# A change to a kernel

A Trainium2 kernel in Tile for eight cores. Each change is traced through the code before it is run; then its result is given, and at the end why.

## The inputs

From the reference program:

~~~python
kernel_name = 'mk_flamingo_gated_d1_seqx_r8_e7659c'
~~~

The reference program's inputs, by name, type and shape, before any split over the cores:

~~~text
x: bfloat16 [8, 256, 128]
ctx_1024: bfloat16 [8, 1601, 128]
mask_SxS2_fk0: bfloat16 [256, 1601]
g_xattn: bfloat16 [1]
g_ffn: bfloat16 [1]
L0_xattn_Wq: bfloat16 [128, 128]
L0_xattn_bq: bfloat16 [128]
L0_xattn_Wk: bfloat16 [128, 128]
L0_xattn_bk: bfloat16 [128]
L0_xattn_Wv: bfloat16 [128, 128]
L0_xattn_bv: bfloat16 [128]
L0_xattn_Wo: bfloat16 [128, 128]
L0_xattn_bo: bfloat16 [128]
L0_ffn_W_fc: bfloat16 [512, 128]
L0_ffn_b_fc: bfloat16 [512]
L0_ffn_A_fc: bfloat16 [16, 128]
L0_ffn_B_fc: bfloat16 [512, 16]
L0_ffn_W_proj: bfloat16 [128, 512]
L0_ffn_b_proj: bfloat16 [128]
L0_ffn_A_proj: bfloat16 [16, 512]
L0_ffn_B_proj: bfloat16 [128, 16]
~~~

## The kernel

This version passes the check below.

~~~python
import ml_dtypes
import numpy as np
import concourse.bass as bass
import concourse.tile as tile
from concourse import mybir
from concourse.libnrt import ArmIdentity, fabric_of
F32 = mybir.dt.float32
BF16 = mybir.dt.bfloat16
ALU = mybir.AluOpType
ACTF = mybir.ActivationFunctionType
AX = mybir.AxisListType
ET = mybir.EngineType
PSUM = bass.MemoryType.PSUM
CORES = ("core_a", "core_b", "hbm")
P = 128
S = 256
D = 128
H = 16
HD = 8
S2 = 1601
W = 400
K0 = S2 - W
NT = 3
DEAD = -1e8
LEFT = W - NT * P
SP2 = S2 + 1
EARLY = 1280
KT = (S2 + P - 1) // P
FF = 512
R = 16
MAGIC = 12582912.0
EPS = 1e-5
ARMS = 512
NODE = 128
SCALE = HD ** -0.5
LNS = 60 * float(np.log(2.0))
def input_shard_spec():
    return {"x": (CORES, None, None), "ctx_1024": (CORES, None, None)}
def to_rank_zero(arm):
    rank = arm.logical % 8
    node = int(arm) // NODE
    zero = next(a.pa for a in (ArmIdentity(k, n=ARMS) for k in range(node * NODE, (node + 1) * NODE))
                if a.logical == arm.logical - rank)
    me = arm.pa
    mask = fabric_of("TRN2").get_dma_mask(me.rid, int(me.se_id), zero.rid, int(zero.se_id))
    return rank, zero, mask
def kernel(tc, ins, outs):
    nc = tc.nc
    x = ins["x"]
    ctx = ins["ctx_1024"]
    mask = ins["mask_SxS2_fk0"]
    out = outs[0]
    pp = np.arange(P)
    tab = np.zeros((P, H * LEFT + 64), np.float32)
    tab[:, 0:H * LEFT] = np.repeat(pp[:, None] // HD == np.arange(H)[None, :], LEFT, axis=1)
    tab[:, H * LEFT:] = np.repeat(pp[:, None] // LEFT == np.arange(8)[None, :], HD, axis=1)
    table = nc.inline_tensor(tab.astype(ml_dtypes.bfloat16))
    indt = nc.inline_tensor(((pp[:, None] // HD) % 4 == np.arange(4)[None, :]).astype(np.float32))
    with (
        tc.sbuf_pool(name="const", bufs=1) as cp,
        tc.sbuf_pool(name="work", bufs=1) as wp,
        tc.sbuf_pool(name="attn", bufs=6) as ap_,
        tc.tile_pool(name="ps", bufs=2, space=PSUM) as ps,
        tc.tile_pool(name="pm", bufs=2, space=PSUM) as pm,
        tc.tile_pool(name="acc", bufs=1, space=PSUM) as accp,
        tc.manual_schedule(engines={ET.PE, ET.Activation, ET.DVE, ET.Pool, ET.SP}),
    ):
        def big(dtype=F32):
            n = 1024 if dtype == F32 else 2048
            return ps.tile([P, n], dtype, tag="S", name="S")
        def small(dtype=F32):
            n = 512 if dtype == F32 else 1024
            return pm.tile([P, n], dtype, tag="m", name="m")
        def mat(name, src, eng, shape=(P, D)):
            t = wp.tile(list(shape), BF16, name=name)
            eng.dma_start(out=t[:], in_=src)
            return t
        x_sb = mat("x_sb", x[0, :, :].rearrange("(p t) d -> p t d", t=2), nc.sync, (P, 2, D))
        Wq = mat("Wq", ins["L0_xattn_Wq"][:, :], nc.sync)
        nc.scalar.preload_act_table_set("natural_log_exp_and_others")
        cw = mat("cw", ctx[0, K0:S2, :].rearrange("(p t) d -> p t d", t=5), nc.sync, (80, 5, D))
        Wk = mat("Wk", ins["L0_xattn_Wk"][:, :], nc.sync)
        bqr = wp.tile([P, D], BF16, name="bqr")
        nc.vector.memset(bqr[:].bitcast(F32), 0.0)
        nc.sync.dma_start(out=bqr[0:1, :], in_=ins["L0_xattn_bq"][:].unsqueeze(0))
        wrow = mat("wrow", mask[0:1, K0:S2], nc.sync, (1, W))
        gates = wp.tile([P, 2], BF16, name="gates")
        nc.sync.dma_start(out=gates[:, 0:1], in_=ins["g_xattn"][:].unsqueeze(0).to_broadcast([P, 1]))
        nc.sync.dma_start(out=gates[:, 1:2], in_=ins["g_ffn"][:].unsqueeze(0).to_broadcast([P, 1]))
        WW = wp.tile([P, 2, FF], BF16, name="WW")
        nc.sync.dma_start(out=WW[:, 0, :].rearrange("p (c d) -> p c d", c=4),
                          in_=ins["L0_ffn_W_fc"][:, :].rearrange("(c p) d -> p c d", p=P))
        nc.sync.dma_start(out=WW[:, 1, :], in_=ins["L0_ffn_W_proj"][:, :])
        Bf = mat("Bf", ins["L0_ffn_B_fc"][:, :].rearrange("(c p) r -> p c r", p=P), nc.sync, (P, 4, R))
        Bp = mat("Bp", ins["L0_ffn_B_proj"][:, :], nc.sync, (P, R))
        bv = mat("bv", ins["L0_xattn_bv"][:].unsqueeze(1), nc.sync, (D, 1))
        Wo = mat("Wo", ins["L0_xattn_Wo"][:, :], nc.sync)
        Af = mat("Af", ins["L0_ffn_A_fc"][:, :], nc.sync, (R, D))
        Ap = mat("Ap", ins["L0_ffn_A_proj"][:, :], nc.sync, (R, FF))
        bk = mat("bk", ins["L0_xattn_bk"][:].unsqueeze(1), nc.sync, (D, 1))
        bq = mat("bq", ins["L0_xattn_bq"][:].unsqueeze(1), nc.sync, (D, 1))
        bo = mat("bo", ins["L0_xattn_bo"][:].unsqueeze(1), nc.sync, (D, 1))
        bp = mat("bp", ins["L0_ffn_b_proj"][:].unsqueeze(0), nc.sync, (1, D))
        bf = wp.tile([P, FF], BF16, name="bf")
        nc.vector.memset(bf[:].bitcast(F32), 0.0)
        nc.sync.dma_start(out=bf[0:1, :], in_=ins["L0_ffn_b_fc"][:].unsqueeze(0))
        M3 = wp.tile([P, 3, SP2], BF16, name="M3")
        nc.vector.memset(M3[:, :, S2:], 0.0)
        nc.sync.dma_start(out=M3[:, 0:2, 0:S2], in_=mask[:, :].rearrange("(p t) k -> p t k", t=2))
        nc.sync.dma_start(out=M3[0:P - 1, 2, 0:S2], in_=mask[:, :].rearrange("(p t) k -> p t k", t=2)[1:P, 0, :])
        nc.sync.dma_start(out=M3[P - 1:P, 2, 0:S2], in_=mask[S - 1:S, :])
        cd = mat("cd", ctx[0, 0:EARLY, :].rearrange("(p t) d -> p t d", p=P), nc.sync, (P, EARLY // P, D))
        win = wp.tile([100, 4], BF16, name="win")
        nc.sync.dma_start(out=win[:], in_=mask[0, K0:S2].rearrange("(p t) -> p t", t=4))
        dead = wp.tile([120, 11], BF16, name="dead")
        nc.sync.dma_start(out=dead[:], in_=bass.AP(mask.tensor if hasattr(mask, "tensor") else mask, 0, [[10, 120], [1, 11]]))
        ident = cp.tile([P, P], BF16, name="ident")
        nc.gpsimd.memset(ident[:], 0.0)
        nc.gpsimd.affine_select(out=ident[:], in_=ident[:], compare_op=ALU.not_equal, fill=1.0, base=0,
                                pattern=[[-1, P]], channel_multiplier=1)
        ind = cp.tile([P, 4], F32, name="ind")
        nc.gpsimd.dma_start(out=ind[:], in_=indt[:, :])
        Wv = mat("Wv", ins["L0_xattn_Wv"][:, :], nc.gpsimd)
        ct = cp.tile([P, tab.shape[1]], BF16, name="ct")
        nc.gpsimd.dma_start(out=ct[:], in_=table[:, :])
        bm1 = ct[:, 0:H * LEFT].rearrange("p (h k) -> p h k", h=H)
        bm2f = ct[:, H * LEFT:]
        zz = cp.tile([P, S], BF16, name="zz")
        nc.vector.memset(zz[:].bitcast(F32), 0.0)
        ones = cp.tile([P, S], BF16, name="ones")
        nc.vector.memset(ones[:], 1.0)
        many = cp.tile([P, P], BF16, name="many")
        nc.gpsimd.memset(many[:], 2.0 ** 20)
        epst = cp.tile([P, 1], F32, name="epst")
        nc.vector.memset(epst[:], EPS)
        ones2 = cp.tile([2, P], BF16, name="ones2")
        nc.vector.memset(ones2[:], 1.0)
        onesv = cp.tile([P, 4, HD], BF16, name="onesv")
        nc.vector.memset(onesv[:], 1.0)
        Vb, Ob = [], []
        for t in range(NT):
            v = cp.tile([P, 4, 160], BF16, name=f"Vb{t}")
            nc.gpsimd.memset(v[:].rearrange("p g c -> p (g c)").bitcast(F32), 0.0)
            Vb.append(v)
            o = cp.tile([P, 160], BF16, name=f"Ob{t}")
            nc.gpsimd.memset(o[:].bitcast(F32), 0.0)
            Ob.append(o)
        identf = cp.tile([P, P], F32, name="identf")
        nc.vector.tensor_copy(identf[:], ident[:])
        CI = cp.tile([P, 2, D], BF16, name="CI")
        nc.vector.tensor_scalar(CI[:, 0, :], ident[:], -1.0 / D, None, op0=ALU.add)
        nc.vector.tensor_copy(CI[:, 1, :], ident[:])
        roots = [float(np.sqrt(EPS * (D + t))) for t in range(2)]
        part = float(np.float32(roots[0] / P).astype(ml_dtypes.bfloat16))
        epsc = cp.tile([P, 2], BF16, name="epsc")
        nc.vector.memset(epsc[:], part)
        for t in range(2):
            nc.vector.memset(epsc[0:1, t:t + 1], roots[t] - (P - 1) * part)
        mhalf = cp.tile([P, 1], F32, name="mhalf")
        nc.vector.memset(mhalf[:], -0.5)
        limits = cp.tile([P, 9], F32, name="limits")
        for i, v in enumerate((1e30, LNS, LNS, 1e5, 1e30, 1e30, 0.0, 0.0, 0.0)):
            nc.vector.memset(limits[:, i:i + 1], v)
        good = wp.tile([P, 25 + 9], BF16, name="good")
        nc.gpsimd.memset(good[:], 1.0)
        every = [wp.tile([P, n, 2, D], BF16, name=f"every{n}") for n in (3, 4)]
        accV = accp.tile([P, 512], F32, name="accV")
        accS = accp.tile([P, 512], F32, name="accS")
        def warm(n, o, acc=False, cols=S):
            for i in range(n):
                nc.tensor.matmul(o[:, 0:cols], zz[:, 0:P], zz[:, 0:cols], start=not acc, stop=not acc)
        heat = big()
        warm(6, heat)
        warm(1, heat, cols=P)
        xps, cps, side = small(BF16), small(BF16), big()
        xraw = wp.tile([P, S], BF16, name="xraw")
        for t, o in enumerate((xps[:, 0:P], cps[:, 768:768 + P])):
            nc.tensor.transpose(o, x_sb[:, t, :], ident[:])
            nc.scalar.copy(xraw[:, t * P:(t + 1) * P], o)
        st = wp.tile([P, 2, 6], F32, name="st1")
        mvv = wp.tile([P, 2, 2], F32, name="mvv1")
        rs = wp.tile([P, 2, 1], F32, name="rs1")
        for t in range(2):
            nc.vector.bn_stats(st[:, t, :], x_sb[:, t, :])
        for t in range(2):
            nc.vector.bn_aggr(mvv[:, t, :], st[:, t, :])
        nc.scalar.activation(rs[:], mvv[:, :, 1:2], ACTF.Ln, bias=epst[:])
        nc.scalar.activation(rs[:], rs[:], ACTF.Exp, scale=-0.5)
        warm(1, heat, cols=P)
        nc.tensor.matmul(accV[:, 0:D], ones[:, 0:P], Wq[:], start=True, stop=True)
        warm(1, heat, cols=P)
        wsum = wp.tile([P, D], F32, name="wsum")
        nc.vector.tensor_scalar(wsum[:], accV[:, 0:D], -1.0, None, op0=ALU.mult)
        qx = [accS[:, 0:P], side[:, 0:P]]
        qc = [wp.tile([P, D], F32, name=f"qc{t}") for t in range(2)]
        qn = [wp.tile([P, D], BF16, name=f"qn{t}") for t in range(2)]
        for t in range(2):
            nc.tensor.matmul(qx[t], xraw[:, t * P:(t + 1) * P], Wq[:], start=True, stop=True)
            nc.vector.scalar_tensor_tensor(qc[t][:], wsum[:], mvv[:, t, 0:1], qx[t], op0=ALU.mult, op1=ALU.add)
        qps = [accS[:, P:2 * P], side[:, 512:512 + P]]
        cT = wp.tile([P, W], BF16, name="cT")
        for t in range(5):
            o = cps[:, t * 80:(t + 1) * 80] if t < 2 else xps[:, (t - 2) * 80:(t - 1) * 80]
            nc.tensor.transpose(o, cw[:, t, :], ident[0:80, 0:80])
            if t == 1:
                nc.scalar.copy(cT[:, 0:160], cps[:, 0:160])
        nc.scalar.activation(qn[0][:], qc[0][:], ACTF.Copy, scale=rs[:, 0, :])
        nc.vector.tensor_scalar(qn[1][:], qc[1][:], rs[:, 1, :], None, op0=ALU.mult)
        kps = [accV[:, 0:P], cps[:, 512:512 + 2 * P].bitcast(F32)]
        warm(2, heat, cols=P)
        nc.tensor.matmul(qps[0], bqr[:], ones[:, 0:P], start=True, stop=False)
        for o in kps:
            nc.tensor.matmul(o, Wk[:], cT[:, 0:P], start=True, stop=True)
        nc.tensor.matmul(qps[1], bqr[:], ones[:, 0:P], start=True, stop=False)
        for t in range(2):
            nc.tensor.matmul(qps[t], qn[t][:], ident[:], start=False, stop=True)
        kpad = wp.tile([P, 4, W], BF16, name="kpad")
        kT = wp.tile([P, W], BF16, name="kT")
        nc.scalar.activation(kpad[:, 0, 0:P], kps[0], ACTF.Copy, scale=ind[:, 0:1])
        nc.vector.tensor_scalar(kpad[:, 1, 0:P], kps[1], ind[:, 1:2], None, op0=ALU.mult)
        qs = wp.tile([P, S], BF16, name="qs")
        nc.vector.tensor_copy(qs[:, 0:P], qps[0])
        nc.scalar.copy(qs[:, P:S], qps[1])
        nc.vector.tensor_copy(cT[:, 160:W], xps[:, 0:W - 160])
        for j in range(2, 4):
            nc.vector.tensor_scalar(kpad[:, j, 0:P], kps[1], ind[:, j:j + 1], None, op0=ALU.mult)
        def keypad(eng, j):
            eng.tensor_scalar(kpad[:, j, P:W], kT[:, P:W], ind[:, j:j + 1], None, op0=ALU.mult)
        wT = wp.tile([1, W], BF16, name="wT")
        nc.gpsimd.tensor_copy(wT[:].rearrange("o (t p) -> o t p", t=5), wrow[:].rearrange("o (p t) -> o t p", t=5))
        wl = wp.tile([1, 8, LEFT], BF16, name="wl")
        nc.gpsimd.tensor_copy(wl[:], wT[:, NT * P:W].unsqueeze(1).to_broadcast([1, 8, LEFT]))
        cTl = wp.tile([P, 8, LEFT], BF16, name="cTl")
        nc.gpsimd.tensor_copy(cTl[:], cT[:, NT * P:W].unsqueeze(1).to_broadcast([P, 8, LEFT]))
        for e in every:
            nc.gpsimd.memset(e[:].rearrange("p r t d -> p (r t d)").bitcast(F32), 0.0)
        def scores(t, jp, hf):
            s = big()
            for jj in range(2):
                for gi in range(2):
                    r0 = 32 * (2 * hf + gi)
                    nc.tensor.matmul(s[:, gi * 512 + jj * S:gi * 512 + (jj + 1) * S],
                                     kpad[r0:r0 + 32, 2 * jp + jj, t * P:(t + 1) * P], qs[r0:r0 + 32, :],
                                     start=True, stop=True)
            a = ap_.tile([P, 4, S], BF16, name="a")
            nc.scalar.activation(a[:].rearrange("p j q -> p (j q)"), s[:], ACTF.Exp, scale=SCALE)
            return a
        def values(t, jp, aa):
            for jj in range(2):
                j = 2 * jp + jj
                first = t == 0 and j == 0
                for g in range(4):
                    nc.tensor.matmul(accS[32 * g:32 * g + 32, 0:S], Ob[t][:, j * 32:j * 32 + 32],
                                     aa[g // 2][:, (g % 2) * 2 + jj, :], start=first, stop=False,
                                     tile_position=(0, 32 * g))
                for g in range(4):
                    nc.tensor.matmul(accV[32 * g:32 * g + 32, 0:S], Vb[t][:, g, j * 32:j * 32 + 32],
                                     aa[g // 2][:, (g % 2) * 2 + jj, :], start=first, stop=False,
                                     tile_position=(0, 32 * g))
        def scores_left():
            s = big()
            for hf in range(2):
                r0 = 64 * hf
                nc.tensor.matmul(s[:, hf * 512:hf * 512 + S], kblk[r0:r0 + 64, :, :].rearrange("p h k -> p (h k)"),
                                 qs[r0:r0 + 64, :], start=True, stop=True)
            a = ap_.tile([P, 4, S], BF16, name="a")
            nc.scalar.activation(a[:, 0:2, :], s[:].rearrange("p (a q) -> p a q", a=2)[:, :, 0:S], ACTF.Exp,
                                 scale=SCALE)
            return a
        def values_left(a):
            for g in range(4):
                nc.tensor.matmul(accS[32 * g:32 * g + 32, 0:S], OL[:, (g % 2) * 32:(g % 2) * 32 + 32], a[:, g // 2, :],
                                 start=False, stop=True, tile_position=(0, 32 * g))
            for g in range(4):
                nc.tensor.matmul(accV[32 * g:32 * g + 32, 0:S], VL[:, g // 2, (g % 2) * 32:(g % 2) * 32 + 32],
                                 a[:, g // 2, :], start=False, stop=True, tile_position=(0, 32 * g))
        pairs = [(t, jp) for t in range(NT) for jp in range(2)]
        A = {}
        def sc_(i):
            t, jp = pairs[i // 2]
            A[i] = scores(t, jp, i % 2)
        def va_(p):
            values(*pairs[p], (A[2 * p], A[2 * p + 1]))
        tg1 = wp.tile([P, 2], F32, name="tg1")
        nc.scalar.activation(tg1[:], gates[:], ACTF.Exp, scale=-2.0)
        wkp = heat[:, 512:512 + NT + 1]
        warm(2, heat, cols=P)
        for t in range(NT + 1):
            l = wT[:, t * P:(t + 1) * P] if t < NT else wl[:].rearrange("p a b -> p (a b)")
            nc.tensor.matmul(wkp[:, t:t + 1], l, ones[0:1, 0:1], start=True, stop=True)
        wk = wp.tile([P, NT + 1], F32, name="wk")
        nc.scalar.activation(wk[:], wkp, ACTF.Exp)
        sc_(0)
        sc_(1)
        nc.tensor.matmul(accV[:, P:W], Wk[:], cT[:, P:W], start=True, stop=True)
        vps = small()
        for t in range(NT):
            nc.tensor.matmul(vps[:, t * P:(t + 1) * P], cT[:, t * P:(t + 1) * P], Wv[:], start=True, stop=True)
        nc.tensor.matmul(vps[:, NT * P:(NT + 1) * P], cTl[:].rearrange("p a b -> p (a b)"), Wv[:],
                         start=True, stop=True)
        nc.vector.tensor_copy(kT[:, P:W], accV[:, P:W])
        for j in range(2):
            keypad(nc.vector, j)
        TW = small(BF16)
        def turn(i):
            for c in range(4):
                nc.tensor.transpose(TW[:, i * FF + c * P:i * FF + (c + 1) * P], WW[:, i, c * P:(c + 1) * P], ident[:])
        sc_(2)
        turn(0)
        turn(1)
        sc_(3)
        mx = wp.tile([P, 2], BF16, name="mx")
        for i in range(2):
            nc.vector.tensor_reduce(mx[:, i:i + 1], WW[:, i, :], axis=AX.X, op=ALU.max, apply_absolute_value=True)
        warm(2, accV)
        mxT = accS[0:2, 0:P // 2].bitcast(BF16)
        nc.tensor.transpose(mxT, mx[:], ident[:])
        sc_(4)
        warm(2, accV)
        def buildv(t):
            (nc.gpsimd if t else nc.vector).tensor_scalar(
                Ob[t][:].rearrange("p (j c) -> p j c", c=40)[:, :, 0:HD], onesv[:], wk[:, t:t + 1], None, op0=ALU.mult)
            nc.vector.tensor_scalar(Vb[t][:].rearrange("p g (j c) -> p g j c", c=40)[:, :, :, 0:HD],
                                    vps[:, t * P:(t + 1) * P].rearrange("p (g j d) -> p g j d", g=4, j=4),
                                    wk[:, t:t + 1], None, op0=ALU.mult)
        buildv(0)
        for j in range(2, 4):
            keypad(nc.gpsimd, j)
        mr = wp.tile([2, 1], F32, name="mr")
        nc.vector.tensor_reduce(mr[:], mxT, axis=AX.X, op=ALU.max)
        dg = wp.tile([2, 2], BF16, name="dg")
        nc.vector.tensor_scalar(dg[:], identf[0:2, 0:2], mr[:], None, op0=ALU.mult)
        nc.tensor.matmul(accV[:, 0:2], ones2[:], dg[:], start=True, stop=True)
        nc.vector.tensor_scalar(tg1[:], tg1[:], 1.0, None, op0=ALU.add)
        nc.vector.reciprocal(tg1[:], tg1[:])
        sc = wp.tile([P, 4], F32, name="sc")
        nc.vector.tensor_scalar(sc[:, 0:2], accV[:, 0:2], 1.0 / 127.0, None, op0=ALU.mult)
        nc.vector.tensor_scalar(sc[:, 2:4], tg1[:], 2.0, -1.0, op0=ALU.mult, op1=ALU.add)
        isc = wp.tile([P, 2], F32, name="isc")
        nc.vector.reciprocal(isc[:], sc[:, 0:2])
        buildv(1)
        buildv(2)
        VL = wp.tile([P, 2, 64], BF16, name="VL")
        OL = wp.tile([P, 64], BF16, name="OL")
        for hf in range(2):
            nc.vector.scalar_tensor_tensor(VL[:, hf, :], vps[:, NT * P + hf * 64:NT * P + hf * 64 + 64],
                                           wk[:, NT:NT + 1], bm2f, op0=ALU.mult, op1=ALU.mult)
        nc.gpsimd.tensor_scalar(OL[:], bm2f, wk[:, NT:NT + 1], None, op0=ALU.mult)
        kblk = wp.tile([P, 8, LEFT], BF16, name="kblk")
        kl = kT[:, NT * P:W]
        for hf in range(2):
            r0 = hf * 64
            nc.gpsimd.tensor_tensor(kblk[r0:r0 + 64, :, :],
                                    kl[r0:r0 + 64, :].unsqueeze(1).to_broadcast([64, 8, LEFT]),
                                    bm1[r0:r0 + 64, hf * 8:hf * 8 + 8, :], op=ALU.mult)
        sg = wp.tile([P, 1], F32, name="sg")
        nc.gpsimd.tensor_tensor(sg[:], sc[:, 1:2], sc[:, 3:4], op=ALU.mult)
        bp2 = wp.tile([P, D], BF16, name="bp2")
        nc.gpsimd.memset(bp2[:].bitcast(F32), 0.0)
        nc.gpsimd.tensor_scalar(bp2[0:1, :], bp[:], sc[0:1, 3:4], None, op0=ALU.mult)
        WqS = wp.tile([P, D], BF16, name="WqS")
        WkS = wp.tile([P, D], BF16, name="WkS")
        nc.gpsimd.tensor_scalar(WqS[:], Wq[:], 4000.0, None, op0=ALU.mult)
        nc.gpsimd.tensor_scalar(WkS[:], Wk[:], 4000.0, None, op0=ALU.mult)
        tmp = wp.tile([P, 2, FF], F32, name="tmp")
        for i in range(2):
            nc.vector.tensor_scalar(tmp[:, i, :], TW[:, i * FF:(i + 1) * FF], isc[:, i:i + 1], MAGIC,
                                    op0=ALU.mult, op1=ALU.add)
        for i, v in enumerate((sc[:, 0:1], sg[:])):
            nc.vector.tensor_scalar(tmp[:, i, :], tmp[:, i, :], MAGIC + 127.0, MAGIC - 128.0, op0=ALU.min, op1=ALU.max)
            nc.gpsimd.tensor_scalar(tmp[:, i, :], tmp[:, i, :], -MAGIC, v, op0=ALU.add, op1=ALU.mult)
        sc_(5)
        va_(0)
        sc_(6)
        va_(1)
        sc_(7)
        ms = small()
        bps = ms[:, 0:320].bitcast(BF16)
        for c in range(4):
            nc.tensor.transpose(bps[0:R, c * P:(c + 1) * P], Bf[:, c, :], ident[:])
        nc.tensor.transpose(bps[0:R, 512:512 + P], Bp[:], ident[:])
        BT = wp.tile([R, FF + P], BF16, name="BT")
        nc.vector.tensor_scalar(BT[:, 0:FF], bps[0:R, 0:FF], 2.0, None, op0=ALU.mult)
        nc.vector.tensor_scalar(BT[:, FF:], bps[0:R, FF:FF + P], sc[0:R, 3:4], 2.0, op0=ALU.mult, op1=ALU.mult)
        sc_(8)
        va_(2)
        sc_(9)
        nc.tensor.matmul(ms[:, 456:457], Wo[:], bv[:], start=True, stop=True)
        NP = 4
        SUMMED = 2
        mjunk = wp.tile([P, 2 * SP2], BF16, name="mjunk")
        items = [(Wq[:], WqS[:]), (Wk[:], WkS[:])] + [(cd[:, i, :], cd[:, i, :]) for i in range(EARLY // P)]
        items += [(many[:], mjunk[:, c:min(c + P, (SUMMED + 1) * 2 * SP2 // NP)]) for c in range(SUMMED * 2 * SP2 // NP, (SUMMED + 1) * 2 * SP2 // NP, P)]
        NR = 5 + NP
        res = wp.tile([P, NR], F32, name="res")
        junk = wp.tile([P, P], F32, name="junk")
        GOOD = 4 + 4 + 2 + 11 + NR
        done = [0]
        def sums(n):
            for i in range(done[0], min(done[0] + n, len(items))):
                l, r = items[i]
                nc.tensor.matmul(ms[:, 0:r.shape[-1]], l, r, start=(i == 0), stop=(i == len(items) - 1))
            done[0] += n
        WT = [wp.tile([P, FF], BF16, name=f"WT{i}") for i in range(2)]
        def lowrank(i):
            f = small()
            for c in range(4):
                if i == 0:
                    nc.tensor.matmul(f[:, c * P:(c + 1) * P], Af[:], BT[:, c * P:(c + 1) * P], start=True, stop=True)
                else:
                    nc.tensor.matmul(f[:, c * P:(c + 1) * P], Ap[:, c * P:(c + 1) * P], BT[:, FF:FF + P],
                                     start=True, stop=True)
            nc.vector.tensor_tensor(WT[i][:], tmp[:, i, :], f[:], op=ALU.add)
        m3 = M3[:].rearrange("p t k -> p (t k)")
        def differ(i):
            lo, hi = i * 2 * SP2 // NP, (i + 1) * 2 * SP2 // NP
            if i == SUMMED:
                nc.vector.tensor_tensor(mjunk[:, lo:hi], m3[:, lo:hi], m3[:, SP2 + lo:SP2 + hi], op=ALU.not_equal)
                return
            c = 6 + i - (i > SUMMED)
            nc.vector.scalar_tensor_tensor(mjunk[:, lo:hi], m3[:, lo:hi], 1.0, m3[:, SP2 + lo:SP2 + hi], op0=ALU.mult,
                                           op1=ALU.not_equal, accum_out=res[:, c:c + 1])
        WoX = wp.tile([P, 2, D], BF16, name="WoX")
        wmean = wp.tile([P, 1], F32, name="wmean")
        bo1 = wp.tile([P, 1], F32, name="bo1")
        bo2 = wp.tile([P, 1], BF16, name="bo2")
        differ(0)
        lowrank(0)
        differ(1)
        nc.gpsimd.tensor_tensor(bo1[:], bo[:], sc[:, 2:3], op=ALU.mult)
        nc.vector.scalar_tensor_tensor(bo2[:], ms[:, 456:457], sc[:, 2:3], bo1[:], op0=ALU.mult, op1=ALU.add)
        nc.vector.tensor_reduce(wmean[:], Wo[:], axis=AX.X, op=ALU.add)
        nc.gpsimd.tensor_scalar(wmean[:], wmean[:], 1.0 / D, None, op0=ALU.mult)
        nc.gpsimd.tensor_scalar(WoX[:, 0, :], Wo[:], wmean[:], sc[:, 2:3], op0=ALU.subtract, op1=ALU.mult)
        nc.gpsimd.tensor_scalar(WoX[:, 1, :], Wo[:], sc[:, 2:3], None, op0=ALU.mult)
        bqk = wp.tile([P, 2], F32, name="bqk")
        nc.gpsimd.tensor_copy(bqk[:, 0:1], bq[:])
        nc.gpsimd.tensor_copy(bqk[:, 1:2], bk[:])
        nc.gpsimd.tensor_scalar(good[0:100, 0:4], win[:], 2.0, None, op0=ALU.is_le)
        nc.gpsimd.tensor_scalar(good[0:100, 4:8], win[:], -20.0, None, op0=ALU.is_ge)
        nc.gpsimd.tensor_scalar(good[0:100, 8:12], win[:], DEAD, None, op0=ALU.is_le)
        nc.gpsimd.tensor_scalar(good[:, 12:13], bqk[:, 0:1], 100.0, None, op0=ALU.is_le)
        nc.gpsimd.tensor_scalar(good[:, 13:14], bqk[:, 0:1], -100.0, None, op0=ALU.is_ge)
        nc.gpsimd.tensor_scalar(good[0:120, 14:25], dead[:], DEAD, None, op0=ALU.is_le)
        sc_(10)
        va_(3)
        sc_(11)
        differ(2)
        lowrank(1)
        aL = scores_left()
        va_(4)
        va_(5)
        differ(3)
        values_left(aL)
        halves = [slice(t * P, (t + 1) * P) for t in range(2)]
        lnS = wp.tile([P, S], F32, name="lnS")
        def normalise(cT2):
            rec = wp.tile([P, S], F32, name="rec")
            for h in halves:
                nc.scalar.activation(lnS[:, h], accS[:, h], ACTF.Ln)
            for h in halves:
                nc.scalar.activation(rec[:, h], lnS[:, h], ACTF.Exp, scale=-1.0)
            for h in halves:
                nc.vector.tensor_tensor(cT2[:, h], accV[:, h], rec[:, h], op=ALU.mult)
        def finish(cT2, y, sfx, fill, v0, mv1):
            x1p = [small(), accS]
            bob = bo2[:].to_broadcast([P, P])
            for t in range(2):
                o = x1p[t][:, 0:D]
                nc.tensor.matmul(o, xraw[:, halves[t]], CI[:, 0, :], start=True, stop=False)
                nc.tensor.matmul(o, bob, CI[:, 0, :], start=False, stop=False)
                nc.tensor.matmul(x1p[t][:, D:D + 1], ones[:, 0:P], epsc[:, t:t + 1], start=False, stop=False)
                if t == 0:
                    fill(1)
            for t in range(2):
                nc.tensor.matmul(x1p[t][:, 0:D], cT2[:, halves[t]], WoX[:, 0, :], start=False, stop=True)
            fill(8)
            hps = [big(), big()]
            hp = [[hps[0], small()], [hps[1], accV]]
            xtp = [v.bitcast(BF16) for v in (hps[0][:, 512:512 + P // 2], accS[:, 0:P // 2])]
            for t, j in ((0, 0), (1, 0), (1, 1), (0, 1)):
                for c in (2 * j, 2 * j + 1):
                    nc.tensor.matmul(hp[t][j][:, c * P:(c + 1) * P], bf[:, c * P:(c + 1) * P], ones[:, 0:P],
                                     start=(c % 2 == 0), stop=False)
            sq = wp.tile([P, D + 1], F32, name="sq" + sfx)
            rs2 = [wp.tile([P, 1], F32, name=f"rs2{t}" + sfx) for t in range(2)]
            xc = [wp.tile([P, D], BF16, name=f"xc{t}" + sfx) for t in range(2)]
            xn2 = [wp.tile([P, D], BF16, name=f"xn2{t}" + sfx) for t in range(2)]
            xT2 = [wp.tile([P, P], BF16, name=f"xT2{t}" + sfx) for t in range(2)]
            hT = [[wp.tile([P, 2, P], BF16, name=f"hT{t}{j}" + sfx) for j in range(2)] for t in range(2)]
            st2 = wp.tile([P, 6], F32, name="st2" + sfx)
            fill(0)
            nc.scalar.activation(sq[:], x1p[0][:, 0:D + 1], ACTF.Square, scale=D ** -0.5, accum_out=v0)
            nc.scalar.activation(rs2[0][:], v0, ACTF.Ln)
            nc.scalar.copy(xc[0][:], x1p[0][:, 0:D])
            nc.scalar.activation(rs2[0][:], rs2[0][:], ACTF.Exp, scale=-0.5)
            nc.scalar.preload_act_table_set("gelu_and_others")
            nc.vector.bn_stats(st2[:], x1p[1][:, 0:D + 1])
            nc.vector.bn_aggr(mv1, st2[:])
            nc.gpsimd.tensor_tensor(rs2[1][:], mv1[:, 1:2], mhalf[:], op=ALU.pow)
            nc.vector.tensor_scalar(xn2[0][:], xc[0][:], rs2[0][:], None, op0=ALU.mult)
            nc.vector.tensor_copy(xc[1][:], x1p[1][:, 0:D])
            yps = [v[:, 512:512 + D] for v in hps]
            def early(t):
                o = yps[t]
                nc.tensor.matmul(o, xraw[:, halves[t]], ident[:], start=True, stop=False)
                nc.tensor.matmul(o, bob, ident[:], start=False, stop=False)
                nc.tensor.matmul(o, cT2[:, halves[t]], WoX[:, 1, :], start=False, stop=False)
                nc.tensor.matmul(o, ones[:, 0:P], bp2[:], start=False, stop=False)
            def hidden(t, j):
                for c in (2 * j, 2 * j + 1):
                    nc.tensor.matmul(hp[t][j][:, c * P:(c + 1) * P], WT[0][:, c * P:(c + 1) * P], xT2[t][:],
                                     start=False, stop=(c % 2 == 1))
                nc.scalar.activation(hT[t][j][:].rearrange("p c q -> p (c q)"),
                                     hp[t][j][:, 2 * j * P:2 * (j + 1) * P], ACTF.Gelu)
            early(1)
            fill(9)
            nc.tensor.transpose(xtp[0], xn2[0][:], ident[:])
            fill(10)
            nc.vector.tensor_copy(xT2[0][:], xtp[0])
            nc.vector.tensor_scalar(xn2[1][:], xc[1][:], rs2[1][:], (D / (D + 1)) ** 0.5, op0=ALU.mult, op1=ALU.mult)
            fill(2)
            nc.tensor.transpose(xtp[1], xn2[1][:], ident[:])
            hidden(0, 0)
            hidden(0, 1)
            nc.vector.tensor_copy(xT2[1][:], xtp[1])
            fill(3)
            fill(4)
            hidden(1, 0)
            hidden(1, 1)
            fill(5)
            early(0)
            for t in range(2):
                for c in range(4):
                    nc.tensor.matmul(yps[t], hT[t][c // 2][:, c % 2, :], WT[1][:, c * P:(c + 1) * P],
                                     start=False, stop=(c == 3))
            fill(6)
            for t in range(2):
                nc.scalar.copy(y[:, t, :], yps[t])
        fineb = wp.tile([P, 1], BF16, name="fineb")
        flagt = wp.tile([1, 1], mybir.dt.int32, name="flagt")
        flag = []
        def checks(stage):
            if stage == 1:
                sums(8)
            elif stage == 8:
                pass
            elif stage == 9:
                sums(4)
            elif stage == 10:
                sums(len(items))
            elif stage in (0, 2):
                h = halves[stage // 2]
                nc.vector.tensor_reduce(res[:, 1 + stage // 2:2 + stage // 2], lnS[:, h], axis=AX.X, op=ALU.max, apply_absolute_value=True)
            elif stage == 3:
                nc.vector.scalar_tensor_tensor(junk[:], ms[:, 0:P], 1.0, identf[:], op0=ALU.mult, op1=ALU.mult,
                                               accum_out=res[:, 3:4])
            elif stage == 4:
                nc.vector.tensor_tensor(good[:, 25:25 + NR], res[:], limits[:], op=ALU.is_le)
                with nc.allow_low_precision(reason="counts to 32 are exact"):
                    nc.vector.tensor_reduce(fineb[:], good[:], axis=AX.X, op=ALU.add)
            elif stage == 5:
                nc.tensor.matmul(ms[:, 448:449], ones[:, 0:P], fineb[:], start=True, stop=True)
                nc.vector.tensor_scalar(flagt[:], ms[0:1, 448:449], P * GOOD - 0.5, None, op0=ALU.is_lt)
            elif stage == 6:
                flag.append(nc.values_load(flagt[:], min_val=0, max_val=1,
                                           skip_runtime_bounds_check_because="a comparison gives 0 or 1"))
        def whole_attention(cT3):
            nc.scalar.preload_act_table_set("natural_log_exp_and_others")
            ca = wp.tile([P, KT, D], BF16, name="ca")
            nc.sync.dma_start(out=ca[:, 0:KT - 1, :], in_=ctx[0, 0:(KT - 1) * P, :].rearrange("(c p) d -> p c d", p=P))
            nc.sync.dma_start(out=ca[0:S2 - (KT - 1) * P, KT - 1, :], in_=ctx[0, (KT - 1) * P:, :])
            n = [min(P, S2 - c * P) for c in range(KT)]
            cTa = wp.tile([P, S2], BF16, name="cTa")
            kTa = wp.tile([P, S2], BF16, name="kTa")
            va = wp.tile([P, KT, D], BF16, name="va")
            for c0 in (0, 8):
                o = small(BF16)
                cs = range(c0, min(c0 + 8, KT))
                for c in cs:
                    nc.tensor.transpose(o[:, (c - c0) * P:(c - c0) * P + n[c]], ca[0:n[c], c, :], ident[0:n[c], 0:n[c]])
                w = sum(n[c] for c in cs)
                nc.vector.tensor_copy(cTa[:, c0 * P:c0 * P + w], o[:, 0:w])
            for c0 in range(0, S2, 512):
                o = small()
                w = min(512, S2 - c0)
                nc.tensor.matmul(o[:, 0:w], Wk[:], cTa[:, c0:c0 + w], start=True, stop=True)
                nc.vector.tensor_scalar(kTa[:, c0:c0 + w], o[:, 0:w], bqk[:, 1:2], None, op0=ALU.add)
            for c in range(KT):
                o = small()
                nc.tensor.matmul(o[0:n[c], 0:D], cTa[:, c * P:c * P + n[c]], Wv[:], start=True, stop=True)
                nc.vector.tensor_copy(va[0:n[c], c, :], o[0:n[c], 0:D])
            mk = wp.tile([P, S2], BF16, name="mk")
            qh = wp.tile([P, P], BF16, name="qh")
            sa = wp.tile([P, S2], F32, name="sa")
            pa = wp.tile([P, S2], BF16, name="pa")
            pT = wp.tile([P, KT, P], BF16, name="pT")
            st = wp.tile([P, 2], F32, name="st")
            cq = wp.tile([P, D], BF16, name="cq")
            for t in range(2):
                nc.vector.tensor_scalar(mk[:], M3[:, t, 0:S2], -3e38, None, op0=ALU.max)
                for h in range(H):
                    nc.vector.tensor_scalar(qh[:], qs[:, halves[t]], bm1[:, h, 0:1], None, op0=ALU.mult)
                    for c0 in range(0, S2, 1024):
                        o = big()
                        e = min(1024, S2 - c0)
                        for b in range(0, e, 512):
                            w = min(512, e - b)
                            nc.tensor.matmul(o[:, b:b + w], qh[:], kTa[:, c0 + b:c0 + b + w], start=True, stop=True)
                        nc.vector.scalar_tensor_tensor(sa[:, c0:c0 + e], o[:, 0:e], SCALE, mk[:, c0:c0 + e],
                                                       op0=ALU.mult, op1=ALU.add)
                    nc.vector.tensor_reduce(st[:, 0:1], sa[:], axis=AX.X, op=ALU.max, negate=True)
                    nc.scalar.activation(pa[:], sa[:], ACTF.Exp, bias=st[:, 0:1], accum_out=st[:, 1:2])
                    nc.vector.reciprocal(st[:, 1:2], st[:, 1:2])
                    for c0 in (0, 8):
                        o = small(BF16)
                        cs = range(c0, min(c0 + 8, KT))
                        for c in cs:
                            nc.tensor.transpose(o[0:n[c], (c - c0) * P:(c - c0 + 1) * P], pa[:, c * P:c * P + n[c]],
                                                ident[:])
                        full = [c for c in cs if n[c] == P]
                        nc.vector.tensor_copy(pT[:, c0:c0 + len(full), :].rearrange("p c q -> p (c q)"),
                                              o[:, 0:len(full) * P])
                        if len(full) < len(cs):
                            c = cs[-1]
                            nc.vector.tensor_copy(pT[0:n[c], c, :], o[0:n[c], (c - c0) * P:(c - c0 + 1) * P])
                    for c in range(KT):
                        nc.tensor.matmul(accV[:, 0:HD], pT[0:n[c], c, :], va[0:n[c], c, h * HD:(h + 1) * HD],
                                         start=(c == 0), stop=(c == KT - 1))
                    nc.vector.tensor_scalar(cq[:, h * HD:(h + 1) * HD], accV[:, 0:HD], st[:, 1:2], None, op0=ALU.mult)
                o = small(BF16)
                nc.tensor.transpose(o[:, 0:P], cq[:], ident[:])
                nc.vector.tensor_copy(cT3[:, halves[t]], o[:, 0:P])
        cT2 = wp.tile([P, S], BF16, name="cT2")
        y = wp.tile([P, 2, D], BF16, name="y")
        with tc.collective(replica_groups=[list(range(8))], shared_outs=[e[:] for e in every], sems=2) as cc:
            normalise(cT2)
            finish(cT2, y, "", checks, res[:, 0:1], res[:, 4:6])
            with tc.If(flag[0], preferred_fallthrough_block=False):
                cT3 = wp.tile([P, S], BF16, name="cT3")
                whole_attention(cT3)
                vw = wp.tile([P, 3], F32, name="vw")
                finish(cT3, y, "w", lambda stage: None, vw[:, 0:1], vw[:, 1:3])
            masks = [to_rank_zero(ArmIdentity(k, n=ARMS)) for k in range(8)]
            groups = (range(1, 4), range(4, 8))
            for arm in tc.SwitchCoreId([ET.Pool], n=ARMS):
                rank, zero, mask = to_rank_zero(arm)
                if rank:
                    cc.remote_dma(every[rank // 4][:, rank - groups[rank // 4][0], :, :], y[:],
                                  remote_sem=cc.sems[rank // 4], pid=zero.pnc, routing_id=zero.rid,
                                  dma_engine_mask=mask)
                else:
                    cc.wait_entry_barrier(synchronizes=[e[:] for e in every])
                    for g in range(2):
                        total = sum(m.bit_count() for r, _, m in masks if r in groups[g])
                        cc.wait_inc(cc.sems[g], total, acquire=[every[g][:]])
        ov = out[:, :, :].rearrange("r (p t) d -> p r t d", t=2)
        nc.scalar.dma_start(out=ov[:, 0, :, :], in_=y[:])
        for g in range(2):
            nc.sync.dma_start(out=ov[:, groups[g][0]:groups[g][-1] + 1, :, :], in_=every[g][:])
~~~

## The check

Each version is built for the chip and then run in the instruction-level simulator with its race detector on. The run must end, and the outputs must be finite and agree with the reference within bounds. A version can fail by a data race, a semaphore race, a deadlock, NaN or inf, wrong values, a read of memory that it has not written, or a refusal by the build. The simulator fills memory that was never written with NaN and refuses most reads of bytes that still belong to an earlier tile. Tile gives a tile its slot at its first write; tiles of one tag take their slots in the order in which the code first writes them, while other ready work may be reordered; a deadlock over slots is found when the kernel is built.

## Change 1, to the kernel above

~~~diff
--- before.py
+++ after.py
@@ -156,8 +156,6 @@
         nc.vector.memset(epsc[:], part)
         for t in range(2):
             nc.vector.memset(epsc[0:1, t:t + 1], roots[t] - (P - 1) * part)
-        mhalf = cp.tile([P, 1], F32, name="mhalf")
-        nc.vector.memset(mhalf[:], -0.5)
         limits = cp.tile([P, 9], F32, name="limits")
         for i, v in enumerate((1e30, LNS, LNS, 1e5, 1e30, 1e30, 0.0, 0.0, 0.0)):
             nc.vector.memset(limits[:, i:i + 1], v)
@@ -478,13 +476,16 @@
             hps = [big(), big()]
             hp = [[hps[0], small()], [hps[1], accV]]
             xtp = [v.bitcast(BF16) for v in (hps[0][:, 512:512 + P // 2], accS[:, 0:P // 2])]
-            for t, j in ((0, 0), (1, 0), (1, 1), (0, 1)):
+            def bias(t, j):
                 for c in (2 * j, 2 * j + 1):
                     nc.tensor.matmul(hp[t][j][:, c * P:(c + 1) * P], bf[:, c * P:(c + 1) * P], ones[:, 0:P],
                                      start=(c % 2 == 0), stop=False)
+            bias(0, 0)
+            bias(1, 0)
+            bias(1, 1)
             sq = wp.tile([P, D + 1], F32, name="sq" + sfx)
             rs2 = [wp.tile([P, 1], F32, name=f"rs2{t}" + sfx) for t in range(2)]
-            xc = [wp.tile([P, D], BF16, name=f"xc{t}" + sfx) for t in range(2)]
+            xc = wp.tile([P, D], BF16, name="xc" + sfx)
             xn2 = [wp.tile([P, D], BF16, name=f"xn2{t}" + sfx) for t in range(2)]
             xT2 = [wp.tile([P, P], BF16, name=f"xT2{t}" + sfx) for t in range(2)]
             hT = [[wp.tile([P, 2, P], BF16, name=f"hT{t}{j}" + sfx) for j in range(2)] for t in range(2)]
@@ -492,14 +493,13 @@
             fill(0)
             nc.scalar.activation(sq[:], x1p[0][:, 0:D + 1], ACTF.Square, scale=D ** -0.5, accum_out=v0)
             nc.scalar.activation(rs2[0][:], v0, ACTF.Ln)
-            nc.scalar.copy(xc[0][:], x1p[0][:, 0:D])
             nc.scalar.activation(rs2[0][:], rs2[0][:], ACTF.Exp, scale=-0.5)
             nc.scalar.preload_act_table_set("gelu_and_others")
             nc.vector.bn_stats(st2[:], x1p[1][:, 0:D + 1])
             nc.vector.bn_aggr(mv1, st2[:])
-            nc.gpsimd.tensor_tensor(rs2[1][:], mv1[:, 1:2], mhalf[:], op=ALU.pow)
-            nc.vector.tensor_scalar(xn2[0][:], xc[0][:], rs2[0][:], None, op0=ALU.mult)
-            nc.vector.tensor_copy(xc[1][:], x1p[1][:, 0:D])
+            nc.gpsimd.tensor_scalar(rs2[1][:], mv1[:, 1:2], -0.5, None, op0=ALU.pow)
+            nc.vector.tensor_scalar(xn2[0][:], x1p[0][:, 0:D], rs2[0][:], None, op0=ALU.mult)
+            nc.vector.tensor_copy(xc[:], x1p[1][:, 0:D])
             yps = [v[:, 512:512 + D] for v in hps]
             def early(t):
                 o = yps[t]
@@ -514,11 +514,12 @@
                 nc.scalar.activation(hT[t][j][:].rearrange("p c q -> p (c q)"),
                                      hp[t][j][:, 2 * j * P:2 * (j + 1) * P], ACTF.Gelu)
             early(1)
+            bias(0, 1)
             fill(9)
             nc.tensor.transpose(xtp[0], xn2[0][:], ident[:])
             fill(10)
             nc.vector.tensor_copy(xT2[0][:], xtp[0])
-            nc.vector.tensor_scalar(xn2[1][:], xc[1][:], rs2[1][:], (D / (D + 1)) ** 0.5, op0=ALU.mult, op1=ALU.mult)
+            nc.vector.tensor_scalar(xn2[1][:], xc[:], rs2[1][:], (D / (D + 1)) ** 0.5, op0=ALU.mult, op1=ALU.mult)
             fill(2)
             nc.tensor.transpose(xtp[1], xn2[1][:], ident[:])
             hidden(0, 0)
~~~

### Trace

1. The diff, hunk by hunk.
- Hunk 1 drops the const tile `mhalf` ([128,1] F32) and its DVE memset.
- Hunk 2 turns the bias loop over `(0,0),(1,0),(1,1),(0,1)` into `def bias(t, j)`, called for the first three pairs only. `xc` becomes one [128,128] BF16 tile instead of a list of two.
- Hunk 3 drops the ScalarE copy of `x1p[0]` into `xc[0]`. The pow becomes `nc.gpsimd.tensor_scalar(..., -0.5, None, op0=ALU.pow)`, and `xn2[0]` now reads `x1p[0][:, 0:D]` from PSUM. `xc[:]` takes `x1p[1]`.
- Hunk 4 places `bias(0, 1)` after `early(1)`, and `xn2[1]` reads `xc[:]`. The buffers touched are tag `m` (pool `pm`, two slots), tag `S`, `accV`, `accS`, `rs2`, `xn2`, `xc`.

2. Removed names. Does any reader of `mhalf` remain? Its only use was `nc.gpsimd.tensor_tensor(rs2[1][:], mv1[:, 1:2], mhalf[:], op=ALU.pow)`, which is replaced. Are `xc[0]` or `xc[1]` still indexed? The three old uses were the ScalarE copy (gone), the `xn2[0]` input (now `x1p[0]`), and the `xc[1]` pair (now `xc[:]`). The single `xc` is written by `nc.vector.tensor_copy(xc[:], x1p[1][:, 0:D])` before `xn2[1]` reads it. SBUF use only shrinks. `bias` as a function name is local to `finish`; the keyword `bias=` elsewhere is unrelated.

3. Slots of tag `m`. Two slots exist. Order of first writes near the end: `ms` (the Bf transposes), `f` of `lowrank(0)`, `f` of `lowrank(1)`, `x1p[0]`, `hp[0][1]`. `ms` lives until `checks(5)`, which writes `ms[:, 448:449]` and reads `ms[0:1, 448:449]`. So one slot is held by `ms`, and the two `f` tiles, `x1p[0]` and `hp[0][1]` follow each other in the other. `hp[0][1]` is first written by `bias(0, 1)`, so that PE instruction must wait until every reader of `x1p[0]` has finished.

4. Can that wait close a cycle? The readers of `x1p[0]` are now the Square on ScalarE and `nc.vector.tensor_scalar(xn2[0][:], x1p[0][:, 0:D], rs2[0][:], ...)` on DVE. Both stand before `bias(0, 1)` in the code. Had `bias(0, 1)` stayed in its old place, ahead of the `xn2[0]` line, the PE would have waited on DVE there. The question is whether anything ahead of the `xn2[0]` line needs PE work at or after `bias(0, 1)`.
- ScalarE: Square needs `x1p[0]`, finished by the `WoX[:, 0, :]` matmul with `stop=True`. Ln needs `v0`; Exp needs Ln. No later PE input.
- DVE: `fill(0)` reduces `lnS`, `bn_stats` reads `x1p[1]` (already written), `bn_aggr` follows, then `xn2[0]`. No later PE input.
- PE ahead of `bias(0, 1)`: `bias(0,0)`, `bias(1,0)`, `bias(1,1)`, `early(1)`. They need `hps[0]`, `hps[1]` and `accV`.

`hps[0]` and `hps[1]` take the two `S` slots after the last score tiles, which were read by Exps that precede `normalise`. `accV` is released by the `cT2` multiplies. The chain runs one way, so no deadlock.

5. After the wait, PE goes on to `fill(9)`, which is `sums(4)` into `ms`, then `transpose(xtp[0], xn2[0])`, which needs `xn2[0]` anyway. `sums(8)` in `fill(1)` took items 0 to 7, and stages 9 and 10 take the rest; these counts are untouched. `ms` and `hp[0][1]` are separate slots, so the bank of one is not cleared by the other's start flag.

6. Accumulation flags of `hp[0][1]`. `bias(0, 1)` runs c = 2 with `start=True` on columns 256:384, then c = 3 with `start=False` on 384:512. The Trainium skill's PSUM page says `first_mm` clears the bits of the whole bank, so c = 3 finds clear bits and overwrites. `hidden(0, 1)` later adds `WT[0]` products with `start=False`, and Gelu reads 256:512. Between those no other start hits that slot: the intervening starts write `ms`, `xtp[0]` in the upper bank of `hps[0]`, `xtp[1]` in `accS`, and `hidden` uses none. Program order on PE still puts the bias before `hidden(0, 1)`.

7. The other three groups keep their relative order: `bias(0,0)` in `hps[0]` bank 0, `bias(1,0)` in `hps[1]` bank 0, `bias(1,1)` in `accV` columns 256:512. `early(1)` starts a group in `hps[1]` columns 512:640, the second bank, so it does not clear `bias(1,0)`. For `hps[0]` bank 1, `xtp[0]` is read by the `xT2[0]` copy before `early(0)` starts there.

8. The new DVE read of PSUM. `xn2[0]` takes one PSUM tensor and one SBUF [128,1] pointer scalar `rs2[0]`; output is BF16 in SBUF. The PSUM page allows VectorE one tensor input from PSUM, and pointer scalars do not count. Could DVE and ScalarE touch the `x1p[0]` bank together? `rs2[0]` depends on Ln, which depends on Square's `accum_out`, so Square is over, and the ScalarE copy is gone. Could PE write that bank at the same time? Only `bias(0, 1)`, ordered by the slot release. No collision.

9. Values of `xn2[0]`. Before: `x1p[0]` rounded to BF16 and then scaled. After: fp32 PSUM data scaled and rounded once. The number is at least as accurate. Columns 0:D exclude the epsilon column at index D, as before.

10. The pow on Pool. `mv1[:, 1:2]` is `res[:, 5:6]`, or `vw[:, 2:3]` in the branch; both are SBUF F32, written by `bn_aggr`, and the output `rs2[1]` is SBUF F32, so Pool touches no PSUM. Operand order: `op0` with scalar -0.5 gives input ** -0.5, matching the old input ** mhalf; the reversed reading would need a reverse flag, which is absent. The immediate is fp32 and exact. Whether pow is taken in the scalar form on this engine: the Trainium skill does not say, though the replaced line used the same ALU operation on Pool and tensor_scalar with immediates runs on Pool elsewhere here. A small residual doubt about the build stays open.

11. ScalarE sequence. Ln then Exp now adjoin, with Exp reading `rs2[0]` in place; Tile tracks that dependence. The gelu table preload still follows Exp, and the deleted copy needed no table of its own.

12. Second call, `finish(cT3, y, "w", ...)` under `tc.If`. `fill` does nothing. `ms` is already past its last access, so tag `m` has a free slot for `hp[0][1]`, and the `x1p[0]` release again precedes it. `xc` is named `"xcw"`, so no clash with `"xc"`. `bias` is redefined per call over that call's `hp`.

13. `accS` as `x1p[1]`. It is read by `bn_stats` and the copy to `xc`, and then overwritten by `transpose(xtp[1], ...)` after `xn2[1]`, which needs `xc`. That order is unchanged, and DVE queue order plus the data dependence cover it.

14. Weighing. The riskiest new access is `bias(0, 1)` taking the slot whose tile now has a later DVE reader. It closes because the `xn2[0]` line stands before it and waits on nothing behind it. The scalar pow is the only remaining doubt, a refusal by the build. No other fault was found, so the forecast is a pass.

Verdict before the run: it passes the check (chance of passing: 90 in 100).

### Result

The version was refused by the build.

~~~text
AssertionError: tensor_scalar on nc.gpsimd: op0=pow and op1=bypass must each be one of bypass, add, subtract, mult, max, min, is_equal, is_gt, is_ge, is_le, is_lt, the Pool engine's TENSOR_SCALAR op set (neuron-cc: NCC_IXCG966 "Instruction engine check failed (Pool)"; a bit-vector op pair is a Vector-engine-only form there, NCC_IBIR766). not_equal and the bit-vector ops run on nc.vector.tensor_scalar; divide, pow, mod and abs_max on neither engine's tensor_scalar
~~~

## Trying a fix

Step 10 of the trace left this open as a doubt about the build, and the message settles it: `nc.gpsimd.tensor_scalar(rs2[1][:], mv1[:, 1:2], -0.5, None, op0=ALU.pow)` has op0=pow, outside Pool's tensor_scalar set, and nc.vector's form refuses it too. The accepted form is the `tensor_tensor` with a tile of -0.5, so `mhalf` and its memset must return.

~~~diff
--- before.py
+++ after.py
@@ -157,4 +157,6 @@
         for t in range(2):
             nc.vector.memset(epsc[0:1, t:t + 1], roots[t] - (P - 1) * part)
+        mhalf = cp.tile([P, 1], F32, name="mhalf")
+        nc.vector.memset(mhalf[:], -0.5)
         limits = cp.tile([P, 9], F32, name="limits")
         for i, v in enumerate((1e30, LNS, LNS, 1e5, 1e30, 1e30, 0.0, 0.0, 0.0)):
@@ -498,5 +500,5 @@
             nc.vector.bn_stats(st2[:], x1p[1][:, 0:D + 1])
             nc.vector.bn_aggr(mv1, st2[:])
-            nc.gpsimd.tensor_scalar(rs2[1][:], mv1[:, 1:2], -0.5, None, op0=ALU.pow)
+            nc.gpsimd.tensor_tensor(rs2[1][:], mv1[:, 1:2], mhalf[:], op=ALU.pow)
             nc.vector.tensor_scalar(xn2[0][:], x1p[0][:, 0:D], rs2[0][:], None, op0=ALU.mult)
             nc.vector.tensor_copy(xc[:], x1p[1][:, 0:D])
~~~

The restored tensor_tensor line and its tile are those of the passing kernel, so the refusal should go, and 4 bytes per partition of SBUF return. The rest of the change stays: one `xc`, `xn2[0]` read from PSUM, `bias(0, 1)` after `early(1)`. The refusal may have hidden a slot deadlock there, but the readers of `x1p[0]` precede that first write and wait for nothing behind it. Chance of passing: 92 in 100.

The patched version passed the check.

The run confirms that the build accepts the restored line and that the rest of the change passes; the patched version was not run on a chip. The patch cures the fault and adds no order. It gives up the dropping of `mhalf` and its memset. The forecast's "4 bytes per partition of SBUF" is the tile's data; its slot is padded to 32. The code shows no other `pow` to mend.

## Why change 1 failed

The rule comes from the build's message: legality belongs to the pair of instruction form and op on an engine, not to the op alone. Before the change the power was a Pool `tensor_tensor` whose exponent came from the tile `mhalf`, a different instruction, which this assertion does not cover.

On a chip. The build refuses this version, so no program exists and nothing reaches a chip.

The trace in hindsight. Step 10 met the deciding line and left it open. It then leaned on "the replaced line used the same ALU operation on Pool and tensor_scalar with immediates runs on Pool elsewhere here". That treats op support and instruction form as separable. The printed kernel gave a hint: its Pool `tensor_scalar` calls use only mult, add, subtract, is_le and is_ge, while its only `pow` is a `tensor_tensor` that needs a whole tile for a constant, odd if an immediate would do. That is a hint, not proof; the builder's rule settles it.

Step 14 named the slot of `bias(0, 1)` the riskiest access and put the doubt second. Step 12 derives a free slot for `hp[0][1]` in the second call from `ms` being finished. `whole_attention` reuses both slots of `m` in between, so `hp[0][1]` takes over the slot of a later tile there and depends on that tile's readers. Step 6 counts starts that write `ms` between `bias(0, 1)` and `hidden(0, 1)`. There are none, because `sums` sets `start=(i == 0)` and item 0 ran in `fill(1)`; the only starts in between are the two transposes, so its conclusion holds. The patched version keeps these lines and passed.

To carry over. When a Pool `tensor_tensor` with a constant tile becomes a `tensor_scalar` with an immediate, check the op against that instruction's own list on that engine: `pow` passed in the first form and is refused in the second.
